# A change to a kernel

A Trainium2 kernel in raw Bass. Each change is traced through the code before it is run; then its result is given, and at the end why.

## The inputs

From the reference program:

~~~python
kernel_name = 'mk_lm_tower_d1_tok_ids256_r4_29c906'
~~~

The reference program's inputs, by name, type and shape:

~~~text
x: int32 [8, 512]
L0_tok_token_emb: float32 [8000, 64]
L0_tok_instr_emb: float32 [1024, 64]
L0_tok_arg_emb: float32 [1024, 64]
L0_tok_gamma: float32 [64]
L0_tok_beta: float32 [64]
L0_attn_Wcq: float32 [64, 96]
L0_attn_q_norm_w: float32 [96]
L0_attn_Wq_nope: float32 [96, 512]
L0_attn_Wq_rope: float32 [96, 1024]
L0_attn_Wckv: float32 [64, 32]
L0_attn_kv_norm_w: float32 [32]
L0_attn_Wk_nope: float32 [32, 512]
L0_attn_Wv: float32 [32, 512]
L0_attn_Wk_rope: float32 [64, 64]
L0_attn_W_imp: float32 [64, 1]
L0_attn_Wsel_k: float32 [64, 1536]
L0_attn_Wsel_v: float32 [64, 512]
L0_attn_Wwin_k: float32 [64, 1536]
L0_attn_Wwin_v: float32 [64, 512]
L0_attn_Wgate: float32 [64, 3]
L0_attn_Wproj: float32 [512, 64]
L0_ffn_router_w: float32 [8, 64]
L0_ffn_w1: float32 [8, 64, 64]
L0_ffn_b1: float32 [8, 64]
L0_ffn_w2: float32 [8, 64, 64]
L0_ffn_b2: float32 [8, 64]
~~~

## The kernel

This version passes the check below. Parts that the changes do not touch are left out, as marked.

~~~python
import concourse.bass as bass
from concourse import mybir
from contextlib import ExitStack
B, T, C = 8, 512, 64
P = 128
NT = T // P
TILES = B * NT
NH, NOPE, ROPE, VD = 16, 32, 64, 32
HD = NOPE + ROPE
CQ, CKV = 96, 32
KEEP = 128
QW = NOPE + ROPE + NOPE
LAT = CQ + CKV + ROPE
LATP = LAT + NOPE
NE = 8
# ... lines 16 to 24 stand in the diff
        "L0_attn_Wsel_k", "L0_attn_Wsel_v", "L0_attn_Wwin_k", "L0_attn_Wwin_v", "L0_attn_Wgate",
        "L0_attn_Wproj", "L0_ffn_router_w", "L0_ffn_w1", "L0_ffn_b1", "L0_ffn_w2", "L0_ffn_b2"]
def tower(nc, d, out):
    fp32, bf16, fp16, i32 = mybir.dt.float32, mybir.dt.bfloat16, mybir.dt.float16, mybir.dt.int32
    ALU, ACT, AX = mybir.AluOpType, mybir.ActivationFunctionType, mybir.AxisListType
    ds = bass.ds
    ctx = ExitStack()
    with ctx:
        def sb(name, shape, dt=fp32):
            return ctx.enter_context(nc.sbuf_tensor(name, shape, dt))
# ... lines 35 to 38 left out
        cst = sb("cst", [P, K_END])
        ident = cst[:, K_ID:K_ID + P]
# ... lines 41 to 47 stand in the diff
        gamma_b = sb("gamma_b", [P, C])
# ... lines 49 to 65 left out
        rwT = sb("rwT", [P, NE])
# ... lines 67 to 77 stand in the diff
        lat_all = sb("lat_all", [P, TILES, LATP])
# ... lines 79 to 85 stand in the diff
        st = sb("st", [P, 6, 2 * TILES])
        vall = sb("vall", [P, 9, NH * VD])
        oT = sb("oT", [P, 4, T])
# ... lines 89 to 97 left out
        lat_b = sb("lat_b", [P, NT, LATP])
        xn_b = sb("xn_b", [P, NT, C])
        xnT_b = sb("xnT_b", [P, T])
# ... lines 101 to 120 left out
        ksT = [sb(f"ksT{i}", [P, KEEP]) for i in range(2)]
# ... lines 122 to 129 left out
        osum = sb("osum", [P, NT, VD])
# ... lines 131 to 138 stand in the diff
        O = ps("O", [P, 512])
        X = ps("X", [P, 512])
        s = {n: sem(n) for n in [
# ... lines 142 to 149 left out
            "scores_ready", "max_ready", "probs_ready", "pT_psum", "pT_hi", "pT_sb", "pv_done", "comb_done",
# ... lines 151 to 157 stand in the diff
            def __init__(self, eng, name):
                self.eng, self.sem, self.n = eng, s[name], 0
            def link(self, ins):
                ins.then_inc(self.sem, 1)
                self.n += 1
                self.eng.wait_ge(self.sem, self.n)
        VBANK = [S[0][:, 0:512], S[0][:, 512:1024], S[1][:, 0:512], S[1][:, 512:1024]]
        ZT = PT[:, 7 * P:8 * P]
        TBANK = [X[0:C, :], S[0][0:C, 0:512]]
        LEAD = ["cq", "k1", "qp0", "qp1", "sel", "kp0", "kp1", "qT0", "kT0", "sT0", "qT1"]
# ... lines 168 to 172 left out
        def xbase(b):
            return b * NX + len(LEAD)
# ... lines 175 to 177 left out
        def _(sp):
            def ld(dst, src, name):
                sp.dma_start(dst, src).then_inc(s[name], 16)
# ... lines 181 to 204 left out
            ld(rwT[0:C], d["c_rwT"], w)
            for c in range(4):
# ... lines 207 to 215 stand in the diff
            sp.wait_ge(s["xnT_sb"], B)
            def load_latents(b):
                sp.dma_start(lat_b[:], lat_all[:, ds(b * NT, NT), :]).then_inc(s["ld_lat"], 16)
                sp.dma_start(xn_b[:], xn_all[:, ds(b * NT * C, NT * C)].rearrange("p (t c) -> p t c", t=NT)).then_inc(s["ld_lat"], 16)
            def load_ranks(b):
                sp.dma_start(rank_b[:], rankT[:, ds(b, 1), :].rearrange("p a t -> p (a t)")).then_inc(s["ld_rank"], 16)
# ... lines 222 to 225 left out
            sp.wait_ge(s["phaseA"], 1)
            load_ranks(0)
            with sp.Fori(0, B - 1) as b:
                sp.wait_ge(s["x_ready"], xbase(b) + x_lead("sel") + 1)
                load_latents(b + 1)
# ... lines 231 to 236 stand in the diff
                sp.dma_start(out_v[ds(b, 1)].rearrange("a p t c -> (a p) t c"),
                             h_all[:, ds(b * NT * C, NT * C)].rearrange("p (t c) -> p t c", t=NT)).then_inc(s["stored"], 16)
            sp.wait_ge(s["stored"], 16 * B)
        @block.gpsimd
        def _(g):
            ch = Chain(g, "pool_chain")
            g.memset(ones[:], 1.0).then_inc(s["kconst"], 1)
            g.memset(wknBD[:], 0.0).then_inc(s["kconst"], 1)
            g.memset(wimp[:], 0.0).then_inc(s["kconst"], 1)
            for i in range(2):
                g.memset(kk[i][:, :, 0:NOPE], 0.0).then_inc(s["kconst"], 1)
            g.memset(lat_all[:, :, LAT:LATP], 0.0).then_inc(s["kconst"], 1)
            for i in range(2):
# ... lines 250 to 255 stand in the diff
                for t in range(NT):
# ... lines 257 to 263 left out
            hf, hb = ROPE // 2, B // 2
# ... lines 265 to 300 left out
                g.tensor_tensor(o_b[:, :, ds(hh * VD, VD)], osum[:], obr[par][:, :, 2, :], ALU.add).then_inc(s["osum_done"], 1)
# ... lines 302 to 313 left out
            rope_k(0, 0, 0, xbase(0) + x_lead("kp0"))
# ... lines 315 to 326 stand in the diff
                split_values(1, b, NH - 1)
# ... lines 328 to 330 left out
                rope_q(1, b + 1, 1, xbase(b + 1) + x_lead("qp1"))
# ... lines 332 to 341 stand in the diff
                return nc.scalar.activation(dst, src, ACT.Copy)
            act.sem_inc(s["x_evac"], 1)
            act.sem_inc(s["probs_ready"], 2)
# ... lines 345 to 382 left out
            def probs(u, t, b, U):
                n1, n2, n3 = kblocks(t)
                par = u % 2
                act.wait_ge(s["max_ready"], U + 1)
                act.wait_ge(s["pT_psum"], U + 1)
                for k, (lo, n) in enumerate(((0, n1), (4 * P, n2), (5 * P, n3))):
# ... lines 389 to 395 stand in the diff
                act.wait_ge(s["pv_done"], U + 1)
                for lo, n in ((0, n1), (4 * P, P + n3)):
# ... lines 398 to 405 stand in the diff
                        evac(kwT[1 - p][:], X[:, 0:T], xb + x_index(0, "kT"))
# ... lines 407 to 410 left out
                    if t == 3 and last < 1:
                        evac(qT[p][:], X[:, 0:T], xb + x_index(0, "qT"))
# ... lines 413 to 425 stand in the diff
            def lead(kinds, i, nxt):
# ... lines 427 to 441 left out
                def attended(c):
                    act.wait_ge(s["oT_psum"], (b - 1) * 4 + c + 1)
                    copy(oT[:, c, :], PT[:, 0:512]).then_inc(s["oT_act"], 1)
# ... lines 445 to 459 left out
            for i in range(7):
                lead(LEAD, i, 0)
# ... lines 462 to 471 stand in the diff
            with act.Fori(0, B - 1) as b:
                heads(b)
# ... lines 474 to 516 stand in the diff
            ch = Chain(dve, "dve_chain")
            L = ch.link
            dve.sem_inc(s["comb_done"], 1)
            dve.sem_inc(s["pT_sb"], 1)
# ... lines 521 to 588 left out
            def bc(ap, shape):
                return ap.to_broadcast(shape)
# ... lines 591 to 598 left out
            def layernorm(dst, src, k, n0=0, n1=TILES):
                n = n1 - n0
                s3, d3, q3 = (x[:, n0 * C:n1 * C].rearrange("p (n c) -> p n c", c=C) for x in (src, dst, scr))
                m = st[:, 4, 0:n]
                L(v.tensor_reduce(m, s3, op=ALU.add, axis=AX.X))
                L(v.tensor_scalar(m, m, 1.0 / C, None, ALU.mult))
                L(v.tensor_tensor(d3, s3, bc(m.unsqueeze(2), [P, n, C]), ALU.subtract))
                L(v.tensor_tensor(q3, d3, d3, ALU.mult))
                L(v.tensor_reduce(st[:, 0, 0:n], q3, op=ALU.add, axis=AX.X))
                ins = v.tensor_scalar(st[:, 0, 0:n], st[:, 0, 0:n], 1.0 / C, 1e-5, ALU.mult, ALU.add)
                ins.then_inc(s["var_ready"], 1)
                rsqrt(n, k)
                return v.tensor_tensor(d3, d3, bc(st[:, 2, 0:n].unsqueeze(2), [P, n, C]), ALU.mult)
# ... lines 612 to 625 left out
                v.tensor_scalar(st[:, 0, TILES:], st[:, 5, TILES:], 1.0 / CKV, 1e-6, ALU.mult, ALU.add).then_inc(s["var_ready"], 1)
# ... lines 627 to 705 left out
                                ALU.mult).then_inc(s["comb_done"], 1)
# ... lines 707 to 713 stand in the diff
                    if nxt is not None and last == 1 and t == 1:
# ... lines 715 to 719 left out
                    if last < 2 or t < 1:
# ... lines 721 to 726 stand in the diff
                        value(b + 1, (t - 2) * 2 + 1)
# ... lines 728 to 732 left out
            def attended(b, c):
                dve.wait_ge(s["oT_psum"], b * 4 + c + 1)
                v.tensor_copy(oT[:, c, :], PT[:, 512:1024]).then_inc(s["oT_dve"], 1)
# ... lines 736 to 738 left out
                v.tensor_tensor(hb, O[:, 0:NT * C], hb, ALU.add).then_inc(s["h_done"], 1)
# ... lines 740 to 756 left out
            split_selected(0, xbase(0) + x_lead("sel"))
# ... lines 758 to 766 stand in the diff
                mark_selected(b + 1)
                nxt = xbase(b + 1) - len(LEAD)
# ... lines 769 to 827 stand in the diff
                    dve.wait_ge(s["ffn_gelu"], b * 4 + c + 1)
# ... lines 829 to 843 stand in the diff
            pe.sem_inc(s["pv_done"], 2)
            pe.sem_inc(s["pT_psum"], 2)
# ... lines 846 to 866 left out
            def transposes(name, sb_name, b_lo=0, b_hi=B, behind_evac=None):
                for b in range(b_lo, b_hi):
                    if b >= 2:
                        pe.wait_ge(s[sb_name], b - 1)
                    for t in range(NT):
                        n_ = (b * NT + t) * C
                        last = tp(TBANK[b % 2][:, t * P:(t + 1) * P], xn_all[:, n_:n_ + C], ident)
                    last.then_inc(s[name], 1)
                    if behind_evac is not None and b >= 1:
                        pe.wait_ge(s[sb_name], b)
                        behind_evac(b - 1)
# ... lines 878 to 963 left out
            def scores(u, t, par, U):
                pe.wait_ge(s["probs_ready"], U + 1)
                z = S[u % 2]
                n1, n2, n3 = kblocks(t)
                q = qT[par][:, t * P:(t + 1) * P]
# ... lines 969 to 979 stand in the diff
                    last = tp(PT[:, lo:lo + P], src[:, lo:lo + P], ident)
                last.then_inc(s["pT_psum"], 1)
            def values(u, t, p, U, first):
                pe.wait_ge(s["pT_sb"], U + 2)
# ... lines 984 to 987 left out
                for k, (blocks, v0) in enumerate((([0, 1, 2, 3][:t + 1], 0), ([4], 8),
# ... lines 989 to 991 left out
                    for j, (i, c, a) in enumerate(parts):
                        last = mm(o, w[:, c, blocks[i] * P:(blocks[i] + 1) * P],
# ... lines 994 to 1000 stand in the diff
# ... lines 1001 to 1011 left out
                    if last < 2 or t < 1:
                        if t == 1:
                            pe.wait_ge(s["x_evac"], xb + x_index(0, "kT") + 2)
# ... lines 1015 to 1021 stand in the diff
                    values(u, t, p, U + t, H)
# ... lines 1023 to 1035 left out
                def attended(c):
                    if c >= 2:
                        pe.wait_ge(s[["oT_act", "oT_dve"][c % 2]], (b - 1) * 2 + 1)
                    for t in range(NT):
                        last = tp(PT[:, (c % 2) * 512 + t * P:(c % 2) * 512 + (t + 1) * P], o_b[:, t, c * P:(c + 1) * P], ident)
                    last.then_inc(s["oT_psum"], 1)
# ... lines 1042 to 1068 left out
            def project(b, H):
                pe.wait_ge(s["comb_done"], H + 1)
                pe.wait_ge(s["oT_act"], b * 2 + 2)
                pe.wait_ge(s["oT_dve"], b * 2 + 2)
                for t in range(NT):
# ... lines 1074 to 1083 stand in the diff
            pe.wait_ge(s["rank_ready"], 1)
# ... lines 1085 to 1094 left out
            with pe.Fori(0, B - 1) as b:
                heads(b)
                nxt = xbase(b + 1) - len(LEAD)
                for p in range(2):
# ... lines 1099 to 1148 stand in the diff
                    if c == 3:
                        last.then_inc(s["ffn_y"], 1)
                    if more:
                        weights(b + 1, c)
            def back(b, first=False):
                pe.wait_ge(s["ffn_yT"], b + 1)
                if not first:
                    pe.wait_ge(s["ffn_out1"], b)
                pe.nop(nofuse=True)
# ... lines 1158 to 1187 stand in the diff
    c[:, K_ID:K_ID + P] = np.eye(P)
# ... lines 1189 to 1193 left out
    for col, tab in ((K_COS, np.cos(ang)), (K_SIN, np.sin(ang))):
        for t in range(5):
# ... lines 1196 to 1202 stand in the diff
        pair[e, e // 2, e % 2] = 1.0
# ... lines 1204 to 1222 left out
~~~

## The check

Each version is built for the chip and then run in the instruction-level simulator with its race detector on. The run must end, and the outputs must be finite and agree with the reference within bounds. A version can fail by a data race, a semaphore race, a deadlock, NaN or inf, wrong values, a read of memory that it has not written, or a refusal by the build. The simulator fills memory that was never written with NaN and refuses most reads of bytes that still belong to an earlier tile. The race detector takes semaphore waits and drains, with what follows from them, as order. Queue order serves between TensorE's matmuls and transposes, except in the row-tile case below; on another engine it does not order a compute instruction's write after an earlier compute instruction's read, whatever the distance. It also counts as data races, when nothing orders them, two engines on one PSUM bank and 32-partition quadrant, reads included; two matmuls from different row tiles of one tiling mode into one bank and quadrant; and two Pool instructions in which different Q7 cores both read or both write the same 16 partitions, the cores being counted from each operand's start partition. A wait on an engine's compute instruction covers its earlier compute instructions. Most reads of SBUF or PSUM bytes last written under another tensor's name are refused, padding included.

## Change 1, to the kernel above

~~~diff
--- before.py
+++ after.py
@@ -16,9 +16,8 @@
 NEXT_ID = 5
 NEG = -3.0e38
 PARTS = [(0, 4), (4, 6), (6, B)]
-PARTS_FFN = [(0, 5), (5, B)]
 PSCALE = 2.0 ** 15
-K_ID, K_MASK, K_COS, K_SIN, K_IOTA, K_TRI, K_END = 0, 128, 384, 704, 1024, 1152, 1216
+K_ID, K_MASK, K_COS, K_SIN, K_IOTA, K_DESC, K_END = 0, 128, 384, 704, 1024, 1152, 1164
 ARGS = ["x", "L0_tok_token_emb", "L0_tok_instr_emb", "L0_tok_arg_emb", "L0_tok_gamma", "L0_tok_beta",
         "L0_attn_Wcq", "L0_attn_q_norm_w", "L0_attn_Wq_nope", "L0_attn_Wq_rope", "L0_attn_Wckv",
         "L0_attn_kv_norm_w", "L0_attn_Wk_nope", "L0_attn_Wv", "L0_attn_Wk_rope", "L0_attn_W_imp",
@@ -41,7 +40,8 @@
         cos5 = cst[:, K_COS:K_COS + 5 * ROPE].rearrange("p (t r) -> p t r", t=5)
         sin5 = cst[:, K_SIN:K_SIN + 5 * ROPE].rearrange("p (t r) -> p t r", t=5)
         iota_row = cst[:, K_IOTA:K_IOTA + P]
-        tri = cst[:, K_TRI:K_TRI + NE * NE].rearrange("p (a b) -> p a b", a=NE)
+        desc = cst[:, K_DESC:K_DESC + NE]
+        mhalf = cst[:, K_DESC + NE:K_DESC + NE + NT]
         mask_w = cst[:, K_MASK:K_MASK + 2 * P]
         mask_c = sb("mask_c", [P, T])
         ones = sb("ones", [P, P])
@@ -67,11 +67,14 @@
         w1 = sb("w1", [P, 2, 2, C])
         w2 = sb("w2", [P, NE // 2, C])
         b1 = sb("b1", [P, NE // 2])
-        b2 = sb("b2", [3 * NE, C])
-        b2_rest = sb("b2_rest", [3 * NE, C])
-        b2_parts = sb("b2_parts", [3 * NE, 3, P], bf16)
-        pairsel_in = sb("pairsel_in", [3 * NE, NE // 2, P])
-        pairsel = sb("pairsel", [3 * NE, NE // 2, P], bf16)
+        b2 = sb("b2", [P, C])
+        b2_rest = sb("b2_rest", [P, C])
+        b2_parts = sb("b2_parts", [P, 3, P], bf16)
+        pairsel_in = sb("pairsel_in", [P, NE // 2, P])
+        pairsel = sb("pairsel", [P, NE // 2, P], bf16)
+        bst = sb("bst", [P, NT, 6])
+        lnmv = sb("lnmv", [P, NT, 2])
+        lnr = sb("lnr", [P, NT])
         h_all = sb("h_all", [P, TILES * C])
         xn_all = sb("xn_all", [P, TILES * C])
         xnT_all = sb("xnT_all", [P, B * T])
@@ -79,7 +82,11 @@
         gl_all = sb("gl_all", [P, TILES, 3])
         gate_all = sb("gate_all", [P, B, 3])
         rankT = sb("rankT", [P, B, NT])
-        cT_all = lat_all[0:3 * NE].rearrange("p n c -> p (n c)")[:, 0:B * T // 2].bitcast(bf16)
+        lat_f = lat_all[:].rearrange("p n c -> p (n c)")
+        cT_all = lat_f[:, 0:3 * T // 2].bitcast(bf16)
+        cparts = lat_f[:, 1024:1024 + 3 * T].rearrange("p (g t k) -> p g t k", g=3, t=NT)
+        cpart_b = lat_f[:, 2560:2560 + TILES * NE // 2].bitcast(bf16).rearrange("p (n e) -> p n e", e=NE)
+        route = [lat_f[:, 3072 + i * TILES * NE:3072 + (i + 1) * TILES * NE].rearrange("p (n e) -> p n e", e=NE) for i in range(6)]
         big = sb("big", [P, 3, TILES * C])
         cur = big[:, 0, :]
         scr = big[:, 1:3, :].rearrange("p a n -> p (a n)")
@@ -131,8 +138,7 @@
         hT = [vall[:, i, :] for i in range(4)]
         hs = [vall[:, 4 + i, :] for i in range(4)]
         yT = vall[0:C, 8, :]
-        cparts = lat_b[:].rearrange("p t c -> p (t c)")[:, 0:TILES * 3 * NE].rearrange("p (n a e) -> p n a e", n=TILES, a=3)
-        cpart_b = lat_all[:].rearrange("p n c -> p (n c)")[:, B * T // 2:B * T // 2 + TILES * NE // 2].bitcast(bf16).rearrange("p (n e) -> p n e", e=NE)
+        logits = lat_f[:, 2816:2816 + TILES * NE]
         y1 = [o_b[:, i, 0:NT * C] for i in range(2)]
         S = [ps(f"S{i}", [P, 1024]) for i in range(2)]
         PT = ps("PT", [P, 1024])
@@ -151,7 +157,8 @@
             "coef_chain", "osum_part", "osum_done",
             "x_ready", "x_evac", "rope_tmp", "rope_q", "rope_k",
             "oT_psum", "oT_act", "oT_dve", "attn_psum", "h_done",
-            "t2_psum", "t2_sb", "rl_psum", "rexp_in", "rexp_out", "comb_ready", "pairsel_ready", "cT_psum", "cT_sb",
+            "ld_ffn", "ln_chain", "ln_stats", "ln_pool", "xn_row", "t2_psum", "t2_sb", "t2_up", "xn_kept", "rl_psum", "rl_sb",
+            "rexp_in", "rexp_out", "comb", "part_chain", "comb_ready", "pairsel_ready", "cT_psum", "cT_sb",
             "ffn_h", "ffn_gelu", "ffn_cb", "ffn_hs", "ffn_y", "ffn_yT", "ffn_back", "ffn_out1", "ffn_out", "stored"]}
         block = ctx.enter_context(nc.Block())
         class Chain:
@@ -207,9 +214,11 @@
                 ld(w1[(c % 2) * C:(c % 2) * C + C, c // 2], d["L0_ffn_w1"][2 * c:2 * c + 2].rearrange("e i o -> i e o"), w)
             ld(w2[:], d["L0_ffn_w2"].rearrange("(c e) i o -> (e i) c o", e=2), w)
             ld(b1[:], d["c_b1T"], w)
-            for i in range(3):
-                ld(b2[i * NE:(i + 1) * NE, :], d["L0_ffn_b2"], w)
-                ld(pairsel_in[i * NE:(i + 1) * NE], d["c_pair"].rearrange("e (c m) -> e c m", c=NE // 2), w)
+            for g_ in range(4):
+                for i in range(3):
+                    r = 32 * g_ + i * NE
+                    ld(b2[r:r + NE, :], d["L0_ffn_b2"], "ld_ffn")
+                    ld(pairsel_in[r:r + NE], d["c_pair"].rearrange("e (c m) -> e c m", c=NE // 2), "ld_ffn")
             sp.wait_ge(s["kconst"], 3)
             ld(wimp[0:C, B - 1:B], d["L0_attn_W_imp"], "ld_wimp")
             sp.wait_ge(s["lat_done"], 2)
@@ -231,6 +240,12 @@
                 load_ranks(b + 1)
                 sp.wait_ge(s["x_ready"], xbase(b) + x_index(NH - 3, "kp") + 1)
                 load_rows(b + 1)
+            for b in range(B - 1):
+                sp.wait_ge(s["xn_row"], b + 2)
+                sp.dma_start(xn_all[:, b * NT * C:(b + 1) * NT * C].rearrange("p (t c) -> p t c", t=NT), xn_b[:]).then_inc(s["xn_kept"], 16)
+                sp.wait_ge(s["rl_psum"], b + 1)
+                for half in range(2):
+                    sp.dma_start(xnT_all[half * C:half * C + C, b * T:(b + 1) * T], xnT_b[0:C]).then_inc(s["t2_up"], 16)
             out_v = out.rearrange("b (t p) c -> b p t c", p=P)
             with sp.Fori(0, B) as b:
                 sp.wait_ge(s["ffn_out"], b + 1)
@@ -250,6 +265,11 @@
                 g.memset(vh[i][:, 0, :, VD:VD + 1], 1.0).then_inc(s["ones_col"], 1)
                 g.memset(vh[i][:, 1, :, VD:VD + 1], 0.0).then_inc(s["ones_col"], 1)
             g.sem_inc(s["osum_done"], 2)
+            g.memset(b2[:], 0.0).then_inc(s["kconst"], 1)
+            g.memset(pairsel_in[:], 0.0).then_inc(s["kconst"], 1)
+            g.sem_inc(s["xn_row"], 1)
+            g.sem_inc(s["xn_kept"], 16)
+            g.sem_inc(s["t2_up"], 32)
             g.wait_ge(s["idx_ready"], 1)
             tables = [d["L0_tok_token_emb"], d["L0_tok_instr_emb"], d["L0_tok_arg_emb"]]
             for b in range(B):
@@ -315,12 +335,48 @@
             rope_q(1, 0, 1, xbase(0) + x_lead("qp1"))
             rope_k(1, 0, 1, xbase(0) + x_lead("kp1"))
             split_first(0)
-            def heads(b):
+            def normalise(i, x3):
+                g.wait_ge(s["ln_stats"], i + 1)
+                g.wait_ge(s["xn_kept"], i * 16 + 16)
+                g.nop(nofuse=True)
+                h3 = h_all[:, ds(i * (NT * C), NT * C)].rearrange("p (t c) -> p t c", t=NT)
+                g.tensor_scalar(lnr[:], lnmv[:, :, 1], 1e-5, None, ALU.add).then_inc(s["ln_pool"], 1)
+                g.tensor_tensor(x3, h3, lnmv[:, :, 0:1].to_broadcast([P, NT, C]), ALU.subtract).then_inc(s["ln_pool"], 1)
+                g.wait_ge(s["ln_pool"], i * 3 + 2)
+                g.tensor_tensor(lnr[:], lnr[:], mhalf, ALU.pow).then_inc(s["ln_pool"], 1)
+                g.wait_ge(s["ln_pool"], i * 3 + 3)
+                g.tensor_tensor(x3, x3, lnr[:].unsqueeze(2).to_broadcast([P, NT, C]), ALU.mult).then_inc(s["xn_row"], 1)
+            def weight_parts(b_lo, b_hi, k):
+                n = slice(b_lo * NT, b_hi * NT)
+                c, w = route[0][:, n], route[5][:, n]
+                cb = cpart_b[:, n]
+                def place(i):
+                    for gr in range(3):
+                        lo, hi = max(b_lo, (0, 4, 7)[gr]), min(b_hi, (4, 7, 8)[gr])
+                        if lo < hi:
+                            for t in range(NT):
+                                j = 32 * (lo - (0, 4, 7)[gr]) + i * NE
+                                o = cparts[:, gr, t, 32 * (lo - (0, 4, 7)[gr]):32 * (hi - (0, 4, 7)[gr])]
+                                last = g.tensor_copy(o.rearrange("p (b k) -> p b k", k=32)[:, :, i * NE:(i + 1) * NE],
+                                                     w.rearrange("p (b t) e -> p b t e", t=NT)[:, lo - b_lo:hi - b_lo, t, :])
+                    return last
+                g.wait_ge(s["comb"], k)
+                for i in range(3):
+                    ch.link(g.tensor_copy(cb, c))
+                    ch.link(g.tensor_copy(w, cb))
+                    last = place(i)
+                    if i < 2:
+                        last = g.tensor_tensor(c, c, w, ALU.subtract)
+                        ch.link(last)
+                last.then_inc(s["comb_ready"], 1)
+            def heads(b, rows=False):
                 with g.Fori(0, NH // 2 - 1) as hp:
                     for par in range(2):
                         split_values(1 - par, b, hp * 2 + (par + 1))
                         rope_q(par, b, hp * 2 + (par + 2), xbase(b) + hp * 8 + x_index(par, "qp"))
                         rope_k(par, b, hp * 2 + (par + 2), xbase(b) + hp * 8 + x_index(par, "kp"))
+                        if rows and par == 0:
+                            normalise(hp, xn_b[:])
                         branch_sum(par, b, hp * 2 + par)
             with g.Fori(0, B - 1) as b:
                 heads(b)
@@ -332,10 +388,22 @@
                 branch_sum(1, b, NH - 1)
                 rope_k(1, b + 1, 1, xbase(b + 1) + x_lead("kp1"))
                 split_first(b + 1)
-            heads(B - 1)
+            g.wait_ge(s["ld_ffn"], 16 * 24)
+            ch.link(g.memset(b2_parts[:], 0.0))
+            ch.link(g.tensor_copy(b2_parts[:, 0, 0:C], b2[:]))
+            ch.link(g.tensor_tensor(b2_rest[:], b2[:], b2_parts[:, 0, 0:C], ALU.subtract))
+            ch.link(g.tensor_copy(b2_parts[:, 1, 0:C], b2_rest[:]))
+            g.tensor_tensor(b2_parts[:, 2, 0:C], b2_rest[:], b2_parts[:, 1, 0:C], ALU.subtract)
+            g.memset(lat_f[:, 1024:1024 + 3 * T], 0.0)
+            ch.link(g.tensor_copy(pairsel[:], pairsel_in[:]))
+            g.sem_inc(s["pairsel_ready"], 1)
+            heads(B - 1, True)
             split_values(1, B - 1, NH - 1)
             branch_sum(0, B - 1, NH - 2)
+            weight_parts(0, B - 1, 1)
             branch_sum(1, B - 1, NH - 1)
+            normalise(B - 1, xn_all[:, (B - 1) * NT * C:].rearrange("p (t c) -> p t c", t=NT))
+            weight_parts(B - 1, B, 2)
         @block.scalar
         def _(act):
             def copy(dst, src):
@@ -389,7 +457,7 @@
                     last = nc.scalar.activation(pr[par][:, lo:lo + n], S[par][:, lo:lo + n], ACT.Exp,
                                                 bias=negm[par][:, k:k + 1], scale=-1.0)
                 last.then_inc(s["probs_ready"], 1)
-            def take_hi(u, t, U, keys=None):
+            def take_hi(u, t, U, keys=None, rows=None):
                 par = u % 2
                 n1, n2, n3 = kblocks(t)
                 act.wait_ge(s["pT_psum"], U + 3)
@@ -398,8 +466,16 @@
                     last = nc.scalar.activation(pT[par][:, 0, lo:lo + n], PT[:, lo:lo + n], ACT.Copy, scale=PSCALE)
                     if lo > 0 and keys is not None:
                         last = copy(keys, ZT)
+                    if rows is not None and t == 1 and lo == 0:
+                        act.wait_ge(s["t2_up"], rows * 32 + 32)
+                        last = copy(xnT_b[0:C, 0:2 * P], PT[0:C, 2 * P:4 * P])
+                    if rows is not None and t == 2:
+                        i = 2 if lo == 0 else 3
+                        last = copy(xnT_b[0:C, i * P:(i + 1) * P], PT[0:C, 3 * P:4 * P] if lo == 0 else ZT[0:C])
+                    if rows is not None and t == 0 and lo == 0:
+                        last = copy(logits[:, ds(rows * (NT * NE), NT * NE)], PT[:, P:P + NT * NE])
                     last.then_inc(s["pT_hi"], 1)
-            def turn(b, U, xb, p, last, nxt=None):
+            def turn(b, U, xb, p, last, nxt=None, rows=None):
                 for t in range(NT):
                     u = p * NT + t
                     if t == 0 and last < 2:
@@ -413,13 +489,19 @@
                     if nxt is not None and last in (1, 2):
                         lead(LEAD[:7], (t - 1 if last == 1 else t + 3), nxt)
                     if last < 2 or t < 3:
-                        take_hi(u + 1, (t + 1) % NT, U + t + 1, ksT[1 - p][:] if t == 0 and last < 2 else None)
+                        take_hi(u + 1, (t + 1) % NT, U + t + 1, ksT[1 - p][:] if t == 0 and last < 2 else None, rows)
                     if nxt is not None and last == 2 and t >= 2:
                         if t == 2:
                             act.wait_ge(s["v_split"], b * NH + NH)
                         value(b + 1, (t - 2) * 2)
                     if last < 2 or t < 1:
                         probs(u + 3, (t + 3) % NT, b, U + t + 3)
+                    if last == 1 and nxt is None and t == 1:
+                        route_exp(0, B - 1, 1)
+            def route_exp(b_lo, b_hi, k):
+                act.wait_ge(s["rexp_in"], k)
+                e = route[0][:, b_lo * NT:b_hi * NT]
+                nc.scalar.activation(e, e, ACT.Exp).then_inc(s["rexp_out"], 1)
             def value(b, i):
                 act.wait_ge(s["v_psum"], b * 9 + i + 1)
                 copy(vall[:, i, :], VBANK[i % 4]).then_inc(s["v_act"], 1)
@@ -462,10 +544,11 @@
             value(0, 0)
             value(0, 2)
             behind(0, 0, 0, True)
-            def heads(b):
+            def heads(b, rows=False):
                 with act.Fori(0, NH // 2 - 1) as hp:
                     for p in range(2):
-                        turn(b, b * (NH * NT) + hp * 8 + p * NT, xbase(b) + hp * 8 + p * 4, p, 0)
+                        turn(b, b * (NH * NT) + hp * 8 + p * NT, xbase(b) + hp * 8 + p * 4, p, 0,
+                             rows=hp if rows and p == 1 else None)
             def last_heads(b, nxt):
                 for p in range(2):
                     turn(b, b * (NH * NT) + (NH - 2 + p) * NT, xbase(b) + (NH - 2 + p) * 4, p, 1 + p, nxt)
@@ -474,43 +557,42 @@
                 nxt = xbase(b + 1) - len(LEAD)
                 last_heads(b, nxt)
                 behind(b + 1, nxt, (b + 1) * (NH * NT), False)
-            heads(B - 1)
+            heads(B - 1, True)
             last_heads(B - 1, None)
-            for c in range(0, 4, 2):
-                act.wait_ge(s["oT_psum"], (B - 1) * 4 + c + 1)
-                copy(oT[:, c, :], PT[:, 0:512]).then_inc(s["oT_act"], 1)
-            for b in range(B):
-                for i, (b_lo, b_hi) in enumerate(PARTS_FFN):
-                    if b == (0, 2)[i]:
-                        act.wait_ge(s["var_ready"], 2 * len(PARTS) + 2 + i)
-                        n = (b_hi - b_lo) * NT
-                        nc.scalar.activation(st[:, 1, 0:n], st[:, 0, 0:n], ACT.Sqrt).then_inc(s["std_ready"], 1)
-                act.wait_ge(s["t2_psum"], b + 1)
-                copy(xnT_all[0:C, b * T:(b + 1) * T], TBANK[b % 2])
-                copy(xnT_all[C:P, b * T:(b + 1) * T], TBANK[b % 2]).then_inc(s["t2_sb"], 1)
-            act.wait_ge(s["rexp_in"], 1)
-            nc.scalar.activation(scr[:, 0:TILES * NE], scr[:, 0:TILES * NE], ACT.Exp).then_inc(s["rexp_out"], 1)
-            for b in range(B):
-                act.wait_ge(s["cT_psum"], b + 1)
-                copy(cT_all[:, b * T:(b + 1) * T], PT[0:3 * NE, (b % 2) * 512:(b % 2) * 512 + 512]).then_inc(s["cT_sb"], 1)
             def gelus(b):
                 for c in range(4):
                     act.wait_ge(s["ffn_h"], b * 4 + c + 1)
                     act.wait_ge(s["ffn_hs"], b * 4 + c + 1)
                     nc.scalar.activation(hT[c], S[c // 2][:, (c % 2) * 512:(c % 2) * 512 + 512], ACT.Gelu,
                                          bias=b1[:, c:c + 1]).then_inc(s["ffn_gelu"], 1)
-            def take_y(b, first):
+            def take_y(b):
                 act.wait_ge(s["ffn_y"], b + 1)
-                if not first:
+                if b > 0:
                     act.wait_ge(s["ffn_back"], b)
                 copy(yT, O[0:C, :]).then_inc(s["ffn_yT"], 1)
+            def take_weights(k, rows):
+                act.wait_ge(s["cT_psum"], k + 1)
+                copy(cT_all[0:rows, k * T:(k + 1) * T], X[0:rows, :]).then_inc(s["cT_sb"], 1)
+            def last_rows():
+                act.wait_ge(s["t2_psum"], 1)
+                copy(xnT_all[0:C, (B - 1) * T:], X[0:C, :])
+                copy(xnT_all[C:P, (B - 1) * T:], X[0:C, :]).then_inc(s["t2_sb"], 1)
             gelus(0)
-            gelus(1)
-            take_y(0, True)
-            with act.Fori(0, B - 2) as b:
-                gelus(b + 2)
-                take_y(b + 1, False)
-            take_y(B - 1, False)
+            for c in range(0, 4, 2):
+                act.wait_ge(s["oT_psum"], (B - 1) * 4 + c + 1)
+                copy(oT[:, c, :], PT[:, 0:512]).then_inc(s["oT_act"], 1)
+            take_weights(0, P)
+            take_weights(1, P)
+            for b in range(B):
+                if b < B - 1:
+                    gelus(b + 1)
+                take_y(b)
+                if b == 0:
+                    last_rows()
+                if b == 2:
+                    route_exp(B - 1, B, 2)
+                if b == 5:
+                    take_weights(2, 32)
         @block.vector
         def _(dve):
             v = nc.vector
@@ -707,7 +789,53 @@
             def value(b, i):
                 dve.wait_ge(s["v_psum"], b * 9 + i + 1)
                 v.tensor_copy(vall[:, i, :], VBANK[i % 4]).then_inc(s["v_dve"], 1)
-            def turn(b, H, p, last, nxt=None):
+            def row_stats(i):
+                dve.wait_ge(s["xn_row"], i + 1)
+                for t in range(NT):
+                    last = v.bn_stats(bst[:, t, :], h_all[:, ds(i * (NT * C) + t * C, C)])
+                last.then_inc(s["ln_chain"], 1)
+                dve.wait_ge(s["ln_chain"], i + 1)
+                dve.nop(nofuse=True)
+                for t in range(NT):
+                    last = v.bn_aggr(lnmv[:, t, :], bst[:, t, :])
+                last.then_inc(s["ln_stats"], 1)
+            def choose(b_lo, b_hi, step, k):
+                n0, n1 = b_lo * NT, b_hi * NT
+                n = n1 - n0
+                e, w, oh1, e2, oh2 = (route[i][:, n0:n1] for i in range(5))
+                m, r, m2, f = (st[:, i, 0:n] for i in range(4))
+                def wide(x):
+                    return bc(x.unsqueeze(2), [P, n, NE])
+                def first_of(oh, x, top):
+                    L(v.tensor_tensor(w, x, wide(top), ALU.is_equal))
+                    L(v.tensor_tensor(w, w, bc(desc.unsqueeze(1), [P, n, NE]), ALU.mult))
+                    L(v.tensor_reduce(f, w, op=ALU.max, axis=AX.X))
+                    L(v.tensor_tensor(oh, w, wide(f), ALU.is_equal))
+                if step == 0:
+                    lg = logits[:, n0 * NE:n1 * NE].rearrange("p (n e) -> p n e", e=NE)
+                    L(v.tensor_reduce(m, lg, op=ALU.max, axis=AX.X))
+                    v.tensor_tensor(e, lg, wide(m), ALU.subtract).then_inc(s["rexp_in"], 1)
+                if step == 1:
+                    dve.wait_ge(s["rexp_out"], k)
+                    L(v.tensor_reduce(m, e, op=ALU.add, axis=AX.X))
+                    L(v.reciprocal(r, m))
+                    L(v.tensor_tensor(e, e, wide(r), ALU.mult))
+                    L(v.tensor_reduce(m, e, op=ALU.max, axis=AX.X))
+                if step == 2:
+                    first_of(oh1, e, m)
+                if step == 3:
+                    L(v.scalar_tensor_tensor(e2, oh1, -2.0, e, ALU.mult, ALU.add))
+                    L(v.tensor_reduce(m2, e2, op=ALU.max, axis=AX.X))
+                if step == 4:
+                    first_of(oh2, e2, m2)
+                if step == 5:
+                    v.tensor_tensor(m, m, m2, ALU.add)
+                    L(v.tensor_tensor(oh1, oh1, oh2, ALU.add))
+                    v.tensor_scalar(m, m, 1e-12, None, ALU.max)
+                    L(v.tensor_tensor(e, e, oh1, ALU.mult))
+                    L(v.reciprocal(r, m))
+                    v.tensor_tensor(e, e, wide(r), ALU.mult).then_inc(s["comb"], 1)
+            def turn(b, H, p, last, nxt=None, rows=None):
                 U = H * NT
                 for t in range(NT):
                     u = p * NT + t
@@ -721,6 +849,12 @@
                         maxima(u + 3, (t + 3) % NT, U + t + 3)
                     if last < 2 or t < 3:
                         take_lo(u + 1, (t + 1) % NT, U + t + 1)
+                    if rows is not None and t == 1:
+                        row_stats(rows)
+                    if nxt is None and last == 1:
+                        choose(0, B - 1, t, 1)
+                    if nxt is None and last == 2 and t < 2:
+                        choose(0, B - 1, t + 4, 1)
                     if nxt is not None and last == 2 and t >= 2:
                         if t == 2:
                             dve.wait_ge(s["v_split"], H + 1)
@@ -758,9 +892,9 @@
             value(0, 1)
             value(0, 3)
             behind(0, 0, True)
-            def heads(b):
+            def heads(b, rows=False):
                 with dve.Fori(0, NH // 2 - 1) as hp:
-                    turn(b, b * NH + hp * 2, 0, 0)
+                    turn(b, b * NH + hp * 2, 0, 0, rows=hp if rows else None)
                     turn(b, b * NH + hp * 2 + 1, 1, 0)
             with dve.Fori(0, B - 1) as b:
                 heads(b)
@@ -769,59 +903,14 @@
                 turn(b, b * NH + (NH - 2), 0, 1, nxt)
                 turn(b, b * NH + (NH - 1), 1, 2, nxt)
                 behind(b + 1, (b + 1) * (NH * NT), False)
-            heads(B - 1)
+            heads(B - 1, True)
             turn(B - 1, B * NH - 2, 0, 1)
             turn(B - 1, B * NH - 1, 1, 2)
             attended(B - 1, 1)
             attended(B - 1, 3)
             residual(B - 1)
             dve.wait_ge(s["h_done"], B)
-            for i, (b_lo, b_hi) in enumerate(PARTS_FFN):
-                layernorm(xn_all, h_all, 2 * len(PARTS) + 2 + i, b_lo * NT, b_hi * NT).then_inc(s["xn_ready"], 1)
-            n = TILES * NE
-            e3 = scr[:, 0:n].rearrange("p (n e) -> p n e", e=NE)
-            c3 = scr[:, n:2 * n].rearrange("p (n e) -> p n e", e=NE)
-            big4 = big[:, 0, :].rearrange("p (n a e) -> p n a e", n=TILES, a=NE)
-            eq4 = big[:, 2, :].rearrange("p (n a e) -> p n a e", n=TILES, a=NE)
-            m = st[:, 4, 0:TILES]
-            r3 = st[:, 5, 0:TILES]
-            dve.wait_ge(s["rl_psum"], B)
-            l3 = PT[:, 0:n].rearrange("p (n e) -> p n e", e=NE)
-            L(v.tensor_reduce(m, l3, op=ALU.max, axis=AX.X))
-            v.tensor_tensor(e3, l3, bc(m.unsqueeze(2), [P, TILES, NE]), ALU.subtract).then_inc(s["rexp_in"], 1)
-            dve.wait_ge(s["rexp_out"], 1)
-            L(v.tensor_reduce(m, e3, op=ALU.add, axis=AX.X))
-            L(v.reciprocal(r3, m))
-            L(v.tensor_tensor(e3, e3, bc(r3.unsqueeze(2), [P, TILES, NE]), ALU.mult))
-            for a_ in range(NE):
-                mine = bc(e3[:, :, a_:a_ + 1], [P, TILES, NE])
-                v.tensor_tensor(big4[:, :, a_, :], e3, mine, ALU.is_gt)
-                last = v.tensor_tensor(eq4[:, :, a_, :], e3, mine, ALU.is_equal)
-            L(last)
-            for a_ in range(NE):
-                last = v.tensor_tensor(eq4[:, :, a_, :], eq4[:, :, a_, :], bc(tri[:, a_:a_ + 1, :], [P, TILES, NE]), ALU.mult)
-            L(last)
-            L(v.tensor_tensor(big[:, 0, :], big[:, 0, :], big[:, 2, :], ALU.add))
-            L(v.tensor_reduce(c3, big4, op=ALU.add, axis=AX.X))
-            L(v.tensor_scalar(c3, c3, 2.0, None, ALU.is_lt))
-            L(v.tensor_tensor(c3, c3, e3, ALU.mult))
-            L(v.tensor_reduce(m, c3, op=ALU.add, axis=AX.X))
-            L(v.tensor_scalar(m, m, 1e-12, None, ALU.max))
-            L(v.reciprocal(r3, m))
-            L(v.tensor_tensor(c3, c3, bc(r3.unsqueeze(2), [P, TILES, NE]), ALU.mult))
-            for i in range(2):
-                L(v.tensor_copy(cpart_b, c3))
-                L(v.tensor_copy(cparts[:, :, i, :], cpart_b))
-                last = v.tensor_tensor(c3 if i == 0 else cparts[:, :, 2, :], c3, cparts[:, :, i, :], ALU.subtract)
-                if i == 0:
-                    L(last)
-            last.then_inc(s["comb_ready"], 1)
-            L(v.memset(b2_parts[:], 0.0))
-            L(v.tensor_copy(b2_parts[:, 0, 0:C], b2[:]))
-            L(v.tensor_tensor(b2_rest[:], b2[:], b2_parts[:, 0, 0:C], ALU.subtract))
-            L(v.tensor_copy(b2_parts[:, 1, 0:C], b2_rest[:]))
-            v.tensor_tensor(b2_parts[:, 2, 0:C], b2_rest[:], b2_parts[:, 1, 0:C], ALU.subtract)
-            v.tensor_copy(pairsel[:], pairsel_in[:]).then_inc(s["pairsel_ready"], 1)
+            row_stats(B - 1)
             def expert_scale(b):
                 for c in range(4):
                     dve.wait_ge(s["ffn_cb"], b * 4 + c + 1)
@@ -829,15 +918,27 @@
                     v.tensor_tensor(hs[c], hT[c], PT[:, (c % 2) * 512:(c % 2) * 512 + 512], ALU.mult).then_inc(s["ffn_hs"], 1)
             def finish(b, y):
                 dve.wait_ge(s["ffn_back"], b + 1)
-                v.tensor_tensor(y, X[:, 0:NT * C], xn_all[:, ds(b * (NT * C), NT * C)], ALU.add).then_inc(s["ffn_out1"], 1)
+                v.tensor_tensor(y, X[:, 0:NT * C], xn_all[:, b * (NT * C):(b + 1) * (NT * C)], ALU.add).then_inc(s["ffn_out1"], 1)
                 dve.wait_ge(s["ffn_out1"], b + 1)
-                hb = h_all[:, ds(b * (NT * C), NT * C)]
+                hb = h_all[:, b * (NT * C):(b + 1) * (NT * C)]
                 v.tensor_tensor(hb, y, hb, ALU.add).then_inc(s["ffn_out"], 1)
             expert_scale(0)
-            with dve.Fori(0, B - 1) as b:
-                expert_scale(b + 1)
-                finish(b, y1[0])
-            finish(B - 1, y1[1])
+            for b in range(B):
+                if b < B - 1:
+                    expert_scale(b + 1)
+                if b == 0:
+                    dve.wait_ge(s["rl_psum"], B)
+                    L(v.tensor_copy(logits[:, (B - 1) * NT * NE:], X[:, 0:NT * NE]))
+                    dve.sem_inc(s["rl_sb"], 1)
+                if b == 1:
+                    choose(B - 1, B, 0, 2)
+                if b == 3:
+                    for i in range(1, 4):
+                        choose(B - 1, B, i, 2)
+                if b == 4:
+                    choose(B - 1, B, 4, 2)
+                    choose(B - 1, B, 5, 2)
+                finish(b, y1[b % 2])
         @block.tensor
         def _(pe):
             mm, tp = nc.tensor.matmul, nc.tensor.transpose
@@ -969,11 +1070,27 @@
                 mm(z[:, 0:n1], q, k1T[:, 0:n1], start=True, stop=True)
                 mm(z[:, 4 * P:5 * P], q, ksT[par][:], start=True, stop=True)
                 mm(z[:, 5 * P:5 * P + n3], q, kwT[par][:, (t + 1) * P - n3:(t + 1) * P], start=True, stop=True).then_inc(s["scores_ready"], 1)
-            def turn_probs(u, t, U, keys=None):
+            def turn_rows(i, block):
+                return tp(PT[0:C, block * P:(block + 1) * P], xn_b[:, i, :], ident)
+            def turn_probs(u, t, U, keys=None, rows=None):
                 pe.wait_ge(s["probs_ready"], U + 3)
                 pe.wait_ge(s["pT_sb"], U + 1)
                 n1, n2, n3 = kblocks(t)
                 src = pr[u % 2]
+                if rows is not None and t == 1:
+                    pe.wait_ge(s["xn_row"], rows + 2)
+                    pe.nop(nofuse=True)
+                    turn_rows(0, 2)
+                    turn_rows(1, 3)
+                if rows is not None and t in (0, 2):
+                    pe.nop(nofuse=True)
+                if rows is not None and t == 2:
+                    turn_rows(2, 3)
+                    turn_rows(3, 7)
+                if rows is not None and t == 0:
+                    for i in range(NT):
+                        last = mm(PT[:, P + i * NE:P + (i + 1) * NE], xnT_b[:, i * P:(i + 1) * P], rwT[:], start=True, stop=True)
+                    last.then_inc(s["rl_psum"], 1)
                 if keys is not None:
                     tp(ZT, kk[keys][:, 4, :], ident)
                 for lo in list(range(0, n1, P)) + list(range(4 * P, 5 * P + n3, P)):
@@ -994,7 +1111,7 @@
                                   vh[p][:, a, v0 + i, :],
                                   start=(j == 0), stop=(j == len(parts) - 1))
                 last.then_inc(s["pv_done"], 1)
-            def turn(h, H, xb, p, last, b=None, nxt=None):
+            def turn(h, H, xb, p, last, b=None, nxt=None, rows=None):
                 U = H * NT
                 for t in range(NT):
                     u = p * NT + t
@@ -1015,7 +1132,9 @@
                             pe.wait_ge(s["pT_hi"], 2 * U + 4)
                         scores(u + 3, (t + 3) % NT, p if t < 1 else 1 - p, U + t + 3)
                     if last < 2 or t < 3:
-                        turn_probs(u + 1, (t + 1) % NT, U + t + 1, 1 - p if t == 0 and last < 2 else None)
+                        turn_probs(u + 1, (t + 1) % NT, U + t + 1, 1 - p if t == 0 and last < 2 else None, rows)
+                    if nxt is None and last == 2 and t in (1, 2):
+                        hidden(0, (2 * t - 2, 2 * t - 1))
                     if nxt is not None and last == 2 and t >= 2:
                         value(b, (t - 2) * 2)
                         value(b, (t - 2) * 2 + 1)
@@ -1074,10 +1193,23 @@
                     for c in range(4):
                         last = mm(O[:, t * C:(t + 1) * C], oT[:, c, t * P:(t + 1) * P], wproj[:, c, :], start=(c == 0), stop=(c == 3))
                 last.then_inc(s["attn_psum"], 1)
-            def heads(b):
+            def heads(b, rows=False):
                 with pe.Fori(0, NH // 2 - 1) as hp:
                     for p in range(2):
-                        turn(hp * 2 + p, b * NH + hp * 2 + p, xbase(b) + hp * 8 + p * 4, p, 0)
+                        turn(hp * 2 + p, b * NH + hp * 2 + p, xbase(b) + hp * 8 + p * 4, p, 0,
+                             rows=hp if rows and p == 1 else None)
+            def hidden(b, chunks=(0, 1, 2, 3), between=None):
+                if 0 in chunks and b < B - 1:
+                    pe.wait_ge(s["t2_up"], 32 * (b + 2))
+                for c in chunks:
+                    if b > 0:
+                        pe.wait_ge(s["ffn_gelu"], b * 4 + (c - 3))
+                    pe.nop(nofuse=True)
+                    half = slice((c % 2) * C, (c % 2) * C + C)
+                    mm(S[c // 2][:, (c % 2) * 512:(c % 2) * 512 + 512], w1[half, c // 2].rearrange("i e o -> i (e o)"),
+                       xnT_all[half, b * T:(b + 1) * T], start=True, stop=True).then_inc(s["ffn_h"], 1)
+                    if c == 1 and between is not None:
+                        between()
             pe.wait_ge(s["wqk_split"], 2)
             for kind in LEAD[:4]:
                 lead(kind, 0, 0)
@@ -1099,50 +1231,46 @@
                     turn(NH - 2 + p, b * NH + (NH - 2 + p), xbase(b) + (NH - 2 + p) * 4, p, 1 + p, b + 1, nxt)
                 behind(b + 1, nxt, (b + 1) * NH, False)
                 pe.wait_ge(s["h_done"], b + 1)
-            heads(B - 1)
+            heads(B - 1, True)
             for p in range(2):
                 turn(NH - 2 + p, B * NH - 2 + p, xbase(B - 1) + (NH - 2 + p) * 4, p, 1 + p)
-            pe.wait_ge(s["osum_done"], B * NH + 2)
-            pe.wait_ge(s["pT_sb"], B * NH * NT + 1)
-            for c in range(4):
+            def part_rows(b):
+                k = (0, 4, 7)[sum(b >= e for e in (4, 7))]
+                return slice(32 * (b - k), 32 * (b - k) + 3 * NE), slice((0, 1, 2)[(0, 4, 7).index(k)] * T, (0, 1, 2)[(0, 4, 7).index(k)] * T + T)
+            def turn_weights(k, rows):
+                for t in range(NT):
+                    last = tp(X[0:rows, t * P:(t + 1) * P], cparts[:, k, t, 0:rows], ident)
+                last.then_inc(s["cT_psum"], 1)
+            def attended(c):
                 if c >= 2:
                     pe.wait_ge(s[["oT_act", "oT_dve"][c % 2]], (B - 1) * 2 + 1)
                 for t in range(NT):
                     last = tp(PT[:, (c % 2) * 512 + t * P:(c % 2) * 512 + (t + 1) * P], o_b[:, t, c * P:(c + 1) * P], ident)
                 last.then_inc(s["oT_psum"], 1)
-            project(B - 1, B * NH)
-            pe.wait_ge(s["h_done"], B)
-            pe.wait_ge(s["x_evac"], xbase(B) - len(LEAD) + 1)
-            def router(b):
-                for n_ in range(b * NT, b * NT + NT):
-                    last = mm(PT[:, n_ * NE:(n_ + 1) * NE], xnT_all[:, n_ * P:(n_ + 1) * P], rwT[:], start=True, stop=True)
+            def last_rows():
+                pe.wait_ge(s["xn_row"], B + 1)
+                for t in range(NT):
+                    last = tp(X[0:C, t * P:(t + 1) * P], xn_all[:, ((B - 1) * NT + t) * C:((B - 1) * NT + t + 1) * C], ident)
+                last.then_inc(s["t2_psum"], 1)
+            def last_router():
+                pe.wait_ge(s["t2_sb"], 1)
+                for t in range(NT):
+                    n_ = (B - 1) * NT + t
+                    last = mm(X[:, t * NE:(t + 1) * NE], xnT_all[:, n_ * P:(n_ + 1) * P], rwT[:], start=True, stop=True)
                 last.then_inc(s["rl_psum"], 1)
-            for i, (b_lo, b_hi) in enumerate(PARTS_FFN):
-                pe.wait_ge(s["xn_ready"], len(PARTS) + 1 + i)
-                transposes("t2_psum", "t2_sb", b_lo, b_hi, router)
-            pe.wait_ge(s["t2_sb"], B)
-            router(B - 1)
-            def hidden(b, waits=True, between=None):
-                for c in range(4):
-                    if waits:
-                        pe.wait_ge(s["ffn_gelu"], b * 4 + (c - 3))
-                        pe.nop(nofuse=True)
-                    half = slice((c % 2) * C, (c % 2) * C + C)
-                    mm(S[c // 2][:, (c % 2) * 512:(c % 2) * 512 + 512], w1[half, c // 2].rearrange("i e o -> i (e o)"),
-                       xnT_all[half, b * T:(b + 1) * T], start=True, stop=True).then_inc(s["ffn_h"], 1)
-                    if c == 1 and between is not None:
-                        between()
             def weights(b, c):
                 pe.wait_ge(s["ffn_hs"], b * 4 + c + 3)
                 pe.nop(nofuse=True)
-                mm(PT[:, (c % 2) * 512:(c % 2) * 512 + 512], pairsel[:, c, :], cT_all[:, ds(b * T, T)],
+                r, n = part_rows(b)
+                mm(PT[:, (c % 2) * 512:(c % 2) * 512 + 512], pairsel[r, c, :], cT_all[r, n],
                    start=True, stop=True).then_inc(s["ffn_cb"], 1)
             def outputs(b, first, more=True):
                 if not first:
                     pe.wait_ge(s["ffn_yT"], b)
                     pe.nop(nofuse=True)
+                r, n = part_rows(b)
                 for i in range(3):
-                    mm(O[:], b2_parts[:, i, :], cT_all[:, ds(b * T, T)], start=(i == 0), stop=(i == 2))
+                    mm(O[:], b2_parts[r, i, :], cT_all[r, n], start=(i == 0), stop=(i == 2))
                 for c in range(4):
                     pe.wait_ge(s["ffn_hs"], b * 4 + c + 5)
                     last = mm(O[0:C, :], w2[:, c, :], hs[c], start=False, stop=True, skip_group_check=True)
@@ -1158,30 +1286,47 @@
                 for t in range(NT):
                     last = tp(X[:, t * C:(t + 1) * C], yT[:, t * P:(t + 1) * P], cst[0:C, 0:C])
                 last.then_inc(s["ffn_back"], 1)
-            hidden(0, False)
+            pe.wait_ge(s["osum_done"], B * NH + 2)
+            pe.wait_ge(s["pT_sb"], B * NH * NT + 1)
+            attended(0)
+            attended(1)
+            pe.wait_ge(s["x_evac"], xbase(B) - len(LEAD) + 1)
             pe.wait_ge(s["comb_ready"], 1)
-            for b in range(B):
-                if b >= 2:
-                    pe.wait_ge(s["cT_sb"], b - 1)
-                for t in range(NT):
-                    last = tp(PT[0:3 * NE, (b % 2) * 512 + t * P:(b % 2) * 512 + (t + 1) * P],
-                              cparts[:, b * NT + t].rearrange("p a e -> p (a e)"), ident)
-                last.then_inc(s["cT_psum"], 1)
-            pe.wait_ge(s["cT_sb"], B)
+            pe.nop(nofuse=True)
+            turn_weights(0, P)
+            attended(2)
+            attended(3)
+            pe.wait_ge(s["cT_sb"], 1)
+            turn_weights(1, P)
+            project(B - 1, B * NH)
+            pe.wait_ge(s["cT_sb"], 2)
             pe.wait_ge(s["pairsel_ready"], 1)
             for c in range(4):
                 weights(0, c)
             hidden(1)
+            pe.wait_ge(s["h_done"], B)
             outputs(0, True)
-            hidden(2, between=lambda: back(0, True))
+            last_rows()
+            def first_back():
+                last_router()
+                pe.wait_ge(s["rl_sb"], 1)
+                back(0, True)
+            hidden(2, between=first_back)
             outputs(1, False)
-            for b in range(B - 3):
-                hidden(b + 3, between=lambda: back(b + 1))
-                outputs(b + 2, False)
+            for b in range(3, B):
+                hidden(b, between=lambda: back(b - 2))
+                if b == B - 1:
+                    pass
+                outputs(b - 1, False)
+                if b == B - 2:
+                    pe.wait_ge(s["comb_ready"], 2)
+                    pe.wait_ge(s["ffn_out1"], B - 3)
+                    pe.nop(nofuse=True)
+                    turn_weights(2, 32)
             back(B - 2)
             outputs(B - 1, False, False)
             back(B - 1)
-N_W = 33
+N_W = 27
 def _constants():
     import numpy as np
     c = np.zeros((P, K_END), np.float32)
@@ -1196,7 +1341,8 @@
             rows = tab[(t % NT) * P:(t % NT) * P + P]
             c[:, col + t * ROPE:col + (t + 1) * ROPE] = np.concatenate([rows, rows], 1)
     c[:, K_IOTA:K_IOTA + P] = np.arange(P)
-    c[:, K_TRI:K_TRI + NE * NE] = (np.arange(NE)[None, :] < np.arange(NE)[:, None]).astype(np.float32).reshape(-1)
+    c[:, K_DESC:K_DESC + NE] = NE - np.arange(NE)
+    c[:, K_DESC + NE:K_DESC + NE + NT] = -0.5
     pos = np.tile(np.arange(T, dtype=np.float32), (B, 1))
     pair = np.zeros((NE, NE // 2, 2, P // 2), np.float32)
     for e in range(NE):
~~~

### Trace

1. The diff, hunk by hunk.
- Constants: `PARTS_FFN` and `K_TRI` go; `K_DESC` is 1152 and `K_END` is 1164 (8 + 4 columns).
- SBUF: `b2`, `b2_rest`, `b2_parts`, `pairsel_in`, `pairsel` grow from 24 to 128 partitions; `bst`, `lnmv`, `lnr` are new.
- Views of `lat_all`: `cT_all`, `cparts`, `cpart_b`, `route`, `logits`.
- Semaphores: `ld_ffn`, `ln_chain`, `ln_stats`, `ln_pool`, `xn_row`, `t2_up`, `xn_kept`, `rl_sb`, `comb`, `part_chain`.
- SP: 24 loads on `ld_ffn`; a loop that copies `xn_b` and `xnT_b` out.
- Pool: memsets of `b2` and `pairsel_in`, starting increments, `normalise`, `weight_parts`, the `b2_parts` build.
- ACT: row copies in `take_hi`, `route_exp`, a new tail.
- DVE: `row_stats`, `choose`, a new tail.
- PE: `turn_rows`, router matmuls in PT, `hidden` in the last turn, `part_rows`, a new tail.
- `N_W` goes from 33 to 27; constants are filled.

2. Counts of loads. The removed loop had 3 x 2 = 6 loads on `w`, and 33 - 6 = 27 agrees with `N_W`. The new loop has 4 x 3 x 2 = 24 loads, and Pool waits `g.wait_ge(s["ld_ffn"], 16 * 24)` = 384. Each load adds 16, so the full count means that all landed. The count closes.

3. Views of `lat_all`. `LATP` is 224 and `TILES` is 32, so a row has 7168 fp32. `cT_all` takes [0, 768), `cparts` [1024, 2560), `cpart_b` [2560, 2688), `logits` [2816, 3072), and the six `route` views run from 3072 to 4608. They are disjoint and within the row. The matrices keep the name `lat_all`, so no foreign-name read arises.

4. Normalisation handshake. `xn_row` starts at 1. `row_stats(0)` waits 1, `row_stats(3)` waits 4, `row_stats(7)` waits 8; each `normalise(i)` adds one, so 1 + 7 = 8 is met. `normalise(i)` waits `xn_kept` at 16i + 16: 16 at i = 0 from the starting increment, 64 at i = 3, 128 at i = 7 after seven DMAs. `ln_pool` gains 3 per trip; the waits 3i + 2 and 3i + 3 fit. PE waits `rows + 2` and `B + 1` = 9, both reachable. No deadlock here.

5. `t2_up`. It starts at 32, and each row block adds 32. ACT waits `rows * 32 + 32` before it overwrites `xnT_b`, so the previous pair of DMAs has fully landed before the next pair can start. PE's `32 * (b + 2)` is 64 for b = 0 and 256 for b = 6. Can two pairs in flight fill each other's count? The ACT wait keeps them apart; this closes.

6. Row tiles. `part_rows(0)` gives rows 0:24 and `part_rows(1)` gives 32:56, both used against PT. Can `weights(0, c)` and `weights(1, c)` meet in one bank? `pe.wait_ge(s["ffn_hs"], b * 4 + c + 3)` puts a DVE read of the earlier result between them. In `hidden`, even chunks always use the lower 64 rows and a bank of their own, odd chunks the upper. The O matmuls of successive batches are parted by `pe.wait_ge(s["ffn_yT"], b)`. Closed.

7. Who writes `b2` before Pool reads it? There are now two writers. SP has, in order:
`ld(b2[r:r + NE, :], d["L0_ffn_b2"], "ld_ffn")`
`ld(pairsel_in[r:r + NE], ...)`
`sp.wait_ge(s["kconst"], 3)`.
Pool has `g.memset(b2[:], 0.0).then_inc(s["kconst"], 1)` and `g.memset(pairsel_in[:], 0.0).then_inc(s["kconst"], 1)`. The memsets cover all 128 partitions, the loaded ones 0:24, 32:56, 64:88 and 96:120 included. Does anything order memset before load?

8. The `kconst` count by hand: `ones` 1, `wknBD` 2, `wimp` 3, two `kk` memsets 5, `lat_all` 6, and the new ones come after the `vh` loops as 7 and 8. SP's printed wait asks for 3 and stands after the loads. A wait for 3 would not cover increments 7 and 8 even if it stood before them. Lines 181 to 204, ahead of the loads, are left out, but the diff leaves them unchanged, and the old Pool code shows only six `kconst` increments in its printed lines. The next wait on other work shown in SP, `lat_done`, also follows the loads.

9. Does the other direction hold, memset after load? Pool's only printed wait on the loads is `g.wait_ge(s["ld_ffn"], 16 * 24)`, and it stands far later, before `heads(B - 1, True)`. The memsets come before `g.wait_ge(s["idx_ready"], 1)` and have no wait on SP. So neither direction is ordered: a DMA write of `b2[0:8]` and a Pool write of the same bytes are free to overlap. The Trainium skill, in the DMA page, gives the completion semaphore as the ordering that an author has. With the detector on, this write-write pair is a race. If the memset lands last, the bias and pair selector become zero as well, which would give wrong values later.

10. Is the same pattern present at `wimp`? There the load follows `sp.wait_ge(s["kconst"], 3)`, and the memset is increment 3, so that pair is ordered. The new pair lacks this protection.

11. `xnT_b`. `load_rows(b + 1)` waits for `x_index(NH - 3, "kp") + 1`, which hints that some buffer is read by key projections through head 15. The new ACT copies write `xnT_b[0:C]` from hp = 0 of the last batch. The body of `load_rows` and the projections are left out, so whether the lower half is still needed stays open. It would come long after step 9.

12. Remaining places. `choose` marks ties by the largest `desc`. A non-maximum gives `w` = 0 and `f` is at least 1, so a one-hot results. `x_evac`, `comb_ready` 1 then 2, and `rl_psum` 7 then 8 have matching increments. `finish` reads `xn_all` after `rl_psum` reaches B, which follows Pool's wait for `xn_kept` 128. These close.

13. Weighing. The `b2` and `pairsel_in` writes by SP DMA and by Pool memset are unordered on every schedule and stand at the start of the kernel, ahead of any doubt over `xnT_b`. The forecast is a data race on `b2` (and then `pairsel_in`).

Verdict before the run: it fails with a data race (chance of passing: 7 in 100).

### Result

The version failed with a data race.

~~~text
RaceCondition: Single-core race (core 0)
WRITE(b2) without proper synchronization with prior op WRITE(b2) which is Pool instruction #15, but this WRITE is only synchronized with Pool instructions through #4. The current op is SDMA packets on HWDGE queue of SP (qSPDynamicHW) engines 0,1,2,3,4,5,6,7 (#30 on engine 0).
Prior Instruction I-232 :  PL Memset out=[dt.float32@b2_set:[[64, 128], [1, 64]]] mode=Const constant=0  update:S[kconst]++1
Current Instruction I-82 :  SP DMACopy out=[dt.float32@b2_set:[[64, 8], [1, 64]]] in=[dt.float32@in_L0_ffn_b2_dram_set:[[64, 8], [1, 64]]] queue=qSPDynamicHW mode=Copy oob_is_err=True cce_op=AluOpType.bypass single_packet=False ant_dge_precooked=True  update:S[ld_ffn]+=16
~~~

## Trying a fix

Steps 7 to 9 found this: Pool #15, `memset(b2)`, and the SP load have no order, the load being covered only through #4. Loads must follow both memsets. Another missing wait is printed too: `cT_sb` never reaches 3 on `pe`, before `back(5)` rewrites X and `weights(7, c)` reads `cT_all`.

~~~diff
--- before.py
+++ after.py
@@ -215,4 +215,5 @@
             ld(w2[:], d["L0_ffn_w2"].rearrange("(c e) i o -> (e i) c o", e=2), w)
             ld(b1[:], d["c_b1T"], w)
+            sp.wait_ge(s["part_chain"], 2)
             for g_ in range(4):
                 for i in range(3):
@@ -266,6 +267,6 @@
                 g.memset(vh[i][:, 1, :, VD:VD + 1], 0.0).then_inc(s["ones_col"], 1)
             g.sem_inc(s["osum_done"], 2)
-            g.memset(b2[:], 0.0).then_inc(s["kconst"], 1)
-            g.memset(pairsel_in[:], 0.0).then_inc(s["kconst"], 1)
+            g.memset(b2[:], 0.0).then_inc(s["part_chain"], 1)
+            g.memset(pairsel_in[:], 0.0).then_inc(s["part_chain"], 1)
             g.sem_inc(s["xn_row"], 1)
             g.sem_inc(s["xn_kept"], 16)
@@ -1316,6 +1317,4 @@
             for b in range(3, B):
                 hidden(b, between=lambda: back(b - 2))
-                if b == B - 1:
-                    pass
                 outputs(b - 1, False)
                 if b == B - 2:
@@ -1324,4 +1323,5 @@
                     pe.nop(nofuse=True)
                     turn_weights(2, 32)
+                    pe.wait_ge(s["cT_sb"], 3)
             back(B - 2)
             outputs(B - 1, False, False)
~~~

The otherwise unused `part_chain` gets exactly two increments, from memsets that stand before any printed Pool wait, so SP's wait orders all 24 loads and cannot close a cycle. The wait for `cT_sb` 3 is reachable: ACT needs only `hidden(6)` and `outputs(5)`, both issued earlier. The main risk is a hidden fault in the last batch, above all the reuse of `xnT_b[0:C]`, whose other readers are left out. Chance of passing: 66 in 100.

The patched version passed the check.

The patch cures the race on `b2`, and `pairsel_in` with it; it was not run on a chip. No run tested the `cT_sb` hunk alone. Placed before `hidden(7)`, it also puts the first two chunks of `hidden(7)` after `take_weights(2, 32)`, which the accesses to X and `cT_all` do not need. The forecast's "ACT needs only `hidden(6)` and `outputs(5)`" is false: `act.wait_ge(s["cT_psum"], k + 1)` also needs `turn_weights(2, 32)`, issued just before the wait.

## Why change 1 failed

The deciding rule, from the Trainium skill's overview, is that engines run independently and only a semaphore orders their accesses. A chip could be harmed: a memset landing after a load would erase bias or selector rows (not run). The previous kernel had no memset of `b2`; three loads filled all its 24 rows. The same rule covers `cT_all` and X, where reaching `take_y(5)` on ACT says nothing of the later copy in `take_weights(2, 32)`.

The trace in hindsight. The forecast was right. Steps 7 to 9 decided it and hold. Step 6 leaned on the unprinted starting value of `ffn_hs`, step 12 on left-out `x_evac` increments. The pass of the patched version also settles the `xnT_b` doubt of step 11 for the simulator. Step 12 tested neither `cT_all` nor X: in the failing version the printed waits before `back(5)`, `weights(7, 0)` and `weights(7, 1)` reach no further on ACT than `take_y(5)` and `gelus(6)` (with `ffn_hs` taken to start at 4), both ahead of `take_weights(2, 32)`. A second race is therefore likely there (not run); the patched version adds `pe.wait_ge(s["cT_sb"], 3)` for it.

To carry over. When a change adds a memset under a buffer that a DMA fills, count the memset's own increment and check that a wait of the DMA's issuer before the load covers it, directly or through other semaphores.
